# A change to a kernel

A Trainium2 kernel in raw Bass. Each change is traced through the code before it is run; then its result is given, and at the end why.

## The inputs

The reference program's inputs, by name, type and shape:

~~~text
x: int32 [8, 512]
L0_tok_emb: float32 [8000, 256]
L0_attn_global_memory: float32 [1, 16, 64, 16]
L0_attn_conv_w: float32 [256, 256, 4]
L0_attn_conv_b: float32 [256]
L0_attn_mix_w: float32 [512, 256]
L0_attn_mix_b: float32 [256]
L0_attn_out_w: float32 [256, 256]
L0_attn_out_b: float32 [256]
L0_ffn_ln_g: float32 [256]
L0_ffn_ln_b: float32 [256]
L0_ffn_w_qkv: float32 [3072, 256]
L0_ffn_w_lo: float32 [256, 1024]
L0_ffn_rt_q: float32 [2, 256]
L0_ffn_rt_kv: float32 [2, 256]
L0_ffn_qnorm_g: float32 [2, 256]
L0_ffn_cnorm_g: float32 [2, 256]
L0_ffn_null_kv: float32 [2, 2, 16, 1, 64]
L0_ffn_w_q: float32 [2, 1024, 256]
L0_ffn_w_kv: float32 [2, 2048, 256]
L0_ffn_w_out: float32 [2, 256, 1024]
L1_attn_Wq: float32 [256, 512]
L1_attn_bq: float32 [512]
L1_attn_Wk: float32 [256, 512]
L1_attn_bk: float32 [512]
L1_attn_Wv: float32 [256, 512]
L1_attn_bv: float32 [512]
L1_attn_Wg: float32 [256, 512]
L1_attn_bg: float32 [512]
L1_attn_Wo: float32 [512, 256]
L1_attn_bo: float32 [256]
L1_ffn_rw1: float32 [256, 1024]
L1_ffn_rb1: float32 [1024]
L1_ffn_rw2: float32 [1024, 8]
L1_ffn_rb2: float32 [8]
L1_ffn_ew1: float32 [8, 256, 1024]
L1_ffn_eb1: float32 [8, 1024]
L1_ffn_ew2: float32 [8, 1024, 256]
L1_ffn_eb2: float32 [8, 256]
~~~

## The kernel

This version passes the check below. Parts that the changes do not touch are left out, as marked.

~~~python
from contextlib import ExitStack
import concourse.bass as bass
from concourse import mybir
F32 = mybir.dt.float32
I32 = mybir.dt.int32
BF16 = mybir.dt.bfloat16
ALU = mybir.AluOpType
ACT = mybir.ActivationFunctionType
AX = mybir.AxisListType
P = 128
B, T, C = 8, 512, 256
NT = T // P
VOCAB = 8000
LN_EPS = 1e-5
# ... lines 15 to 17 left out
HCOL = 32
# ... lines 19 to 23 left out
class Scope:
# ... lines 25 to 32 left out
    def sb(self, name, shape, dt=F32):
        return self.ctx.enter_context(self.nc.sbuf_tensor(name, shape, dt))
    def ps(self, name, shape, dt=F32):
        return self.ctx.enter_context(self.nc.psum_tensor(name, shape, dt))
    def sem(self, name):
        s = self.ctx.enter_context(self.nc.semaphore(name))
        self.sems.append(s)
        return s
# ... lines 41 to 53 left out
        self.eng, self.sem, self.n = eng, sem, 0
    def step(self, ins):
        self.n += 1
        ins.then_inc(self.sem, 1)
        self.eng.wait_ge(self.sem, self.n)
# ... lines 59 to 68 left out
def rows(dram, b):
    return dram[bass.ds(b, 1)].rearrange("a (t p) c -> p (a t) c", p=P)
def embed(nc, d):
    with Scope(nc) as s:
# ... lines 73 to 77 left out
        added, stored = s.sem("pe_added"), s.sem("h0_stored")
# ... lines 79 to 101 left out
def layer0_attention(nc, d):
    with Scope(nc) as s:
        ident = s.sb("ident1", [P, P])
# ... lines 105 to 115 left out
        eps = s.sb("eps1", [P, 1])
        def two(name, shape, dt=F32):
            return [s.sb(f"{name}_{k}", shape, dt) for k in range(STREAMS)]
        H = two("h1t", [P, NT, C])
        ST = two("st1", [P, NT, 6])
        MV = two("mv1", [P, NT, 2])
        SD = two("sd1", [P, NT])
        RSTD = two("rstd1", [P, NT])
# ... lines 124 to 126 left out
        XP = [f[:, 0:NT * NH * HV].rearrange("p (t h s) -> p t h s", h=NH, s=HV) for f in XPF]
        XS = [f[:, 0:(NT - 1) * NH * HV].rearrange("p (t c) -> p t c", t=NT - 1) for f in XSF]
        GP = [f[:, 0:NH * HV].rearrange("p (h s) -> p h s", s=HV) for f in GPF]
# ... lines 130 to 132 left out
        AT = two("aT", [KS, NH, T], BF16)
        BT = two("bT", [KS, NH, T], BF16)
        XT = two("xT1", [P, 2, T])
        GA = SA
        OV = [a[:, :, :, :].rearrange("p h s d -> p (h s d)")[:, 0:8 * P].bitcast(F32) for a in SA]
        GT = two("gT", [KS, NH, P], BF16)
        MX = two("mx1", [P, NT, NH])
# ... lines 140 to 142 left out
        EX = two("E1", [P, 2, 1024])
        REC = two("rec1", [P, NH])
# ... lines 145 to 150 left out
        CATT = [e[:, 0, 0:4 * P].rearrange("p (c n) -> p c n", n=P) for e in EX]
        Z = [e[:, 0, 512:512 + C] for e in EX]
        GATE = [e[:, 0, 768:768 + C] for e in EX]
        MIXED = [e[:, 1, 0:C] for e in EX]
        MIXT = [e[:, 1, 256:256 + 2 * P].rearrange("p (c n) -> p c n", n=P) for e in EX]
        SC = [e[0:2 * GR, 1, 512:512 + T] for e in EX]
        PSA = [s.ps(f"psA1_{k}", [P, 2, 512]) for k in range(STREAMS)]
        PSO = [s.ps(f"psO1_{k}", [P, 512]) for k in range(STREAMS)]
        PSX = [s.ps(f"psX1_{k}", [P, 512]) for k in range(STREAMS)]
# ... lines 160 to 209 left out
        CONV, TURN, GTURN, LIMIT, SHIFT, DIFF, UNIT = 1, 4, 12, 14, 22, 23, 25
        GATES = UNIT + NH2 + 2
        SCORE = GATES + 5 * NT
        with nc.Fori(0, B // STREAMS) as pair:
            with nc.Block() as block:
# ... lines 215 to 241 left out
                def _(dve):
                    def program(k):
                        w = sig[k]
                        h, st, mv, sd, rstd, xp, gp, mx, rec = H[k], ST[k], MV[k], SD[k], RSTD[k], XP[k], GP[k], MX[k], REC[k]
                        le, lo, ls, gl, bc, z, gate, m = LE[k], LO[k], LS[k], GL[k], BC[k], Z[k], GATE[k], MIXED[k]
                        psA, psO, psX = PSA[k], PSO[k], PSX[k]
# ... lines 248 to 366 left out
                def _(act):
                    def program(k):
                        w = sig[k]
                        psA, psX, xT, catT, mixT, xp = PSA[k], PSX[k], XT[k], CATT[k], MIXT[k], XP[k]
# ... lines 371 to 431 left out
                def _(pe):
                    def program(k):
                        w = sig[k]
                        xp, xs, gp, xT, aT, bT, gT, E = XP[k], XS[k], GP[k], XT[k], AT[k], BT[k], GT[k], EX[k]
                        psA, psO, psX = PSA[k], PSO[k], PSX[k]
# ... lines 437 to 525 left out
                        def values(i):
                            u, half = i // 2, i % 2
                            kind, n = units[u]
                            pe.wait_ge(w.exp_done, i + 1)
                            if half == 0:
                                pe.wait_ge(w.bc_used, 2)
                                if u:
                                    pe.wait_ge(w.ov_ready, u)
                            if u == 1:
                                pe.wait_ge(w.xs_in, 32)
                            for c in range(8):
                                hd = 8 * half + c
                                if kind == "global":
                                    v = GPF[k][:, HV * hd:HV * hd + HCOL]
                                elif n % 2 == 0:
                                    v = XPF[k][:, HV * (NH * (n // 2) + hd):HV * (NH * (n // 2) + hd) + HCOL]
                                else:
                                    v = XSF[k][:, HV * (NH * (n // 2) + hd):HV * (NH * (n // 2) + hd) + HCOL]
                                last = nc.tensor.matmul(psO[HCOL * (hd % 4):HCOL * (hd % 4) + HCOL, P * (hd // 4):P * (hd // 4) + P],
                                                        v, E[:, i % 2, P * c:P * c + P], start=True, stop=True,
                                                        tile_position=(0, HCOL * (hd % 4)))
                            last.then_inc(w.pv_done, 1)
# ... lines 548 to 609 left out
FH, FD = 16, 64
INNER = FH * FD
HP = FH // 2
GR = 2
NW = NT - 1
NQ, NKV, CTX = 64, 256, T - P
# ... lines 616 to 622 left out
def norm_stats(dve, order, src, st, mv, mv_ready, tiles):
    for j in range(tiles):
        last = dve.bn_stats(st[:, j, :], src[:, j, :])
    order.step(last)
    for j in range(tiles):
        last = dve.bn_aggr(mv[:, j, :], st[:, j, :])
    last.then_inc(mv_ready, 1)
def route(nc, d):
    with Scope(nc) as s:
        ident = s.sb("ident_r", [P, P])
# ... lines 633 to 653 left out
        psT = s.ps("psT_r", [P, 512])
        tables_in, rows_in, cleared = s.sem("tables_in"), s.sem("rows_in"), s.sem("rows_cleared")
        dm_ready, ln_ready, exp_ready = s.sem("dm_ready"), s.sem("ln_ready"), s.sem("exp_ready_r")
        kv_ready, pos_ready, posT_psum, posT_ready, stored = [s.sem(n) for n in (
            "kv_ready", "pos_ready", "posT_psum", "posT_ready", "masks_stored")]
        dve_order = s.sem("dve_order_r")
# ... lines 660 to 737 left out
def local_attention(nc, d):
    QUADS = FH // 4
    items = [(n, f) for n in range(NT) for f in range(QUADS)]
    with Scope(nc) as s:
        ident = s.sb("ident3", [P, P])
# ... lines 743 to 749 left out
        eps = s.sb("eps3", [P, 1])
        x = s.sb("x3", [P, NT, C])
        st = s.sb("st3", [P, NT, 6])
        mv = s.sb("mv3", [P, NT, 2])
        sd = s.sb("sd3", [P, NT])
# ... lines 755 to 766 left out
        E = s.sb("E3", [P, 3, 4, 2 * P])
# ... lines 768 to 771 left out
        psT = s.ps("psT3", [P, 2, 512])
        psO = s.ps("psO3", [P, 2, 512])
# ... lines 774 to 777 left out
        S = {n: s.sem(n + "_3") for n in names}
# ... lines 779 to 796 left out
        TURN, VALUE = 2, 3
# ... lines 798 to 806 left out
        with nc.Fori(0, B) as b:
            with nc.Block() as block:
# ... lines 809 to 882 left out
                def _(act):
# ... lines 884 to 896 left out
                    for t in steps:
                        if t < N:
# ... lines 899 to 902 left out
                            for q in range(4):
                                last = nc.scalar.activation(E[:, t % 3, q, 2 * P - w:], sm[:, t % 2, q, 2 * P - w:], ACT.Exp,
                                                            bias=nm[:, t % 2, q:q + 1], scale=FD ** -0.5, accum_out=rs[:, t % 3, q:q + 1])
# ... lines 906 to 916 left out
                def _(pe):
# ... lines 918 to 950 left out
                    def scores(i):
# ... lines 952 to 957 left out
                        for q in range(4):
                            r = slice(FD * (q % 2), FD * (q % 2) + FD)
                            hp = 2 * f + q // 2
                            c0 = 256 * (q // 2) + 256 - w
# ... lines 962 to 975 left out
                    for t in steps:
# ... lines 977 to 991 left out
                        if 0 <= i < N:
# ... lines 993 to 995 left out
                            for half in range(2):
                                pe.wait_ge(et_ready, 2 * i + half + 1)
                                for c in parts:
                                    for q in (2 * half, 2 * half + 1):
                                        hd = 4 * f + q
                                        r = FD * (q % 2)
                                        last = nc.tensor.matmul(psO[r:r + FD, o, P * half:P * half + P], v[:, n - 1 + c, FD * hd:FD * hd + FD],
                                                                eT[:, i % 2, q, c, :], start=(c == parts[0]), stop=(c == 1),
                                                                tile_position=(0, r))
                            last.then_inc(o_psum, 1)
                        if t >= QUADS_DONE and (t - QUADS_DONE) % QUADS == 0:
# ... lines 1007 to 1009 left out
                            for c in range(HP):
                                last = nc.tensor.matmul(psO[:, o, 0:C], atT[:, n % 2, c, :], wlo[:, c, :], start=(c == 0), stop=(c == HP - 1))
                            last.then_inc(y_psum, 1)
            s.clear(S.values())
def grouped_attention(nc, d):
    KEYS = CTX + 1
    QW = NW * NQ
# ... lines 1017 to 1023 stand in the diff
        qg = s.sb("qg4", [P, GR, 2])
        cg = s.sb("cg4", [P, GR, 2])
        nv = s.sb("nv4", [P, GR, HP, FD])
        x = s.sb("x4", [P, NT, C])
        h = s.sb("h4", [P, NT, C])
        loc = s.sb("loc4", [P, NT, C])
        kvb = s.sb("kvb4", [P, GR, KEYS])
        pos = s.sb("pos4", [P, GR, NW])
        cnt = s.sb("cnt4", [P, GR, NW])
# ... lines 1033 to 1040 stand in the diff
        kT = s.sb("kT4", [P, HP, GR, KEYS])
        v = s.sb("v4", [P, GR, NW, INNER])
        sm = s.sb("sm4", [P, 2, KEYS])
        nm = s.sb("nm4", [P, 4])
        rs = s.sb("rs4", [P, 2, HP])
        rr = s.sb("rr4", [P, HP])
        E = s.sb("E4", [P, 4, KEYS])
# ... lines 1048 to 1054 stand in the diff
        psY = s.ps("psY4", [P, 2, 512])
        w_in, set_up = s.sem("w_in4"), s.sem("set_up4")
        names = ("h_in", "ss_ready", "nrm_ready", "u_ready", "oh_ready", "ut_psum", "uct_ready", "uqt_psum", "uqt_ready",
                 "oht_psum", "oht_ready", "q_psum", "q_ready", "k_psum", "k_ready", "v_psum", "v_ready",
                 "s_psum", "nm_ready", "e_ready", "et_psum", "et_ready", "o_psum", "o_used", "on_ready", "ot_psum", "ot_ready",
                 "og_psum", "og_ready", "y_psum", "h_ready", "stored", "dve_order")
        S = {n: s.sem(n + "_4") for n in names}
        (h_in, ss_ready, nrm_ready, u_ready, oh_ready, ut_psum, uct_ready, uqt_psum, uqt_ready, oht_psum, oht_ready,
         q_psum, q_ready, k_psum, k_ready, v_psum, v_ready, s_psum, nm_ready, e_ready, et_psum, et_ready,
         o_psum, o_used, on_ready, ot_psum, ot_ready, og_psum, og_ready, y_psum, h_ready, stored, dve_order) = S.values()
        with nc.Block() as block:
            @block.sync
            def _(sp):
# ... lines 1068 to 1076 left out
                sp.dma_start(sm[:, 0, 0:HP * GR], d["null_k"]).then_inc(w_in, 16)
# ... lines 1078 to 1084 left out
        TURN, VALUE = 2, 3
        NORM, OTURN, OUT, BACK = 4, 5, 6, 7
# ... lines 1087 to 1091 left out
        with nc.Fori(0, B) as b:
            with nc.Block() as block:
                @block.sync
                def _(sp):
                    sp.dma_start(x[:, :, :], rows(d["x1"], b)).then_inc(h_in, 16)
                    sp.dma_start(pos[:, :, :], d["pos"].rearrange("p (g b w) -> p g b w", g=GR, b=B)[:, :, bass.ds(b, 1), :]
                                 .rearrange("p g b w -> p g (b w)")).then_inc(h_in, 16)
                    for g in range(GR):
                        row = d["kvb"].rearrange("(r b) n -> r b n", b=B)[g * NW + NW - 1, bass.ds(b, 1), :]
                        sp.dma_start(kvb[:, g, 1:KEYS], row.to_broadcast([P, CTX])).then_inc(h_in, 16)
                    sp.dma_start(h[:, :, :], rows(d["h1"], b)).then_inc(h_in, 16)
                    sp.dma_start(loc[:, :, :], rows(d["loc"], b)).then_inc(h_in, 16)
                    sp.wait_ge(h_ready, NT)
                    sp.dma_start(rows(d["h2"], b), h[:, :, :]).then_inc(stored, 16)
                    sp.wait_ge(stored, 16)
                @block.vector
                def _(dve):
# ... lines 1109 to 1113 left out
                    dve.sem_inc(ss_ready, 1)
# ... lines 1115 to 1117 left out
                    for j in range(NT):
                        nc.vector.tensor_scalar(x[:, j, :], x[:, j, :], nrm[:, j:j + 1], C ** 0.5, ALU.mult, ALU.mult).then_inc(u_ready, 1)
                    for g in range(GR):
                        for w in range(NW):
                            nc.vector.tensor_scalar(oh[:, g, w, :], iota[:, :], pos[:, g, w:w + 1], None, ALU.is_equal).then_inc(oh_ready, 1)
# ... lines 1123 to 1145 left out
                    for t in steps:
                        if t < N:
# ... lines 1148 to 1155 left out
                            else:
                                nc.vector.tensor_reduce(nm[:, t % 4:t % 4 + 1], psS[:, t % 2, 0:n], AX.X, ALU.min).then_inc(nm_ready, 1)
# ... lines 1158 to 1170 left out
                        u = ended(t, NORM)
                        if u is not None:
                            order.step(nc.vector.reciprocal(rr[:, :], rs[:, u % 2, :]))
                            dve.wait_ge(o_used, HP * (u + 1))
                            nc.vector.tensor_tensor(on[:, u % 2], on[:, u % 2], rr[:, :, None].to_broadcast([P, HP, FD]),
                                                    ALU.mult).then_inc(on_ready, 1)
                        u = ended(t, OUT)
                        if u is not None:
# ... lines 1179 to 1185 stand in the diff
                            j = w + 1
                            dve.wait_ge(y_psum, w + 1)
                            order.step(nc.vector.tensor_tensor(loc[:, j, :], loc[:, j, :], psY[:, 1, C:2 * C], ALU.add))
                            order.step(nc.vector.tensor_scalar(loc[:, j, :], loc[:, j, :], cnt[:, 0, w:w + 1], None, ALU.mult))
                            nc.vector.tensor_tensor(h[:, j, :], h[:, j, :], loc[:, j, :], ALU.add).then_inc(h_ready, 1)
                    nc.vector.tensor_tensor(h[:, 0, :], h[:, 0, :], loc[:, 0, :], ALU.add).then_inc(h_ready, 1)
                @block.scalar
                def _(act):
# ... lines 1194 to 1201 stand in the diff
                        nc.scalar.copy(kT[:, hp, g, 1:KEYS], psS[:, i % 2, 0:CTX]).then_inc(k_ready, 1)
                    for i in range(GR * NW * 2):
                        act.wait_ge(v_psum, i + 1)
                        g, t, c = i // (2 * NW), i // 2 % NW, i % 2
                        nc.scalar.copy(v[:, g, t, 512 * c:512 * c + 512], psT[:, i % 2, :]).then_inc(v_ready, 1)
                    for t in steps:
                        if t < N:
                            w, g, hp = items[t]
# ... lines 1210 to 1221 left out
                        if 0 <= i < N:
# ... lines 1223 to 1226 left out
                            nc.scalar.copy(eT[:, i % 2, 0:n], psT[:, i % 2, 0:n]).then_inc(et_ready, 1)
                        u = ended(t, OTURN)
                        if u is not None:
# ... lines 1230 to 1232 left out
                            nc.scalar.copy(oT[:, u % 2].rearrange("p c n -> p (c n)"), psY[:, 0, :]).then_inc(ot_ready, 1)
                @block.tensor
                def _(pe):
                    pe.wait_ge(u_ready, NT)
                    for c in range(2):
                        for j in range(NW):
                            last = nc.tensor.transpose(psS[:, c, P * j:P * j + P], x[:, j, P * c:P * c + P], ident[:, :])
                        last.then_inc(ut_psum, 1)
                    pe.wait_ge(oh_ready, GR * NW)
                    for g in range(GR):
# ... lines 1243 to 1254 stand in the diff
                    for i in range(GR * HP):
                        g, hp = i // HP, i % HP
                        if i >= 2:
                            pe.wait_ge(q_ready, i - 1)
                        for c in range(2):
                            last = nc.tensor.matmul(psY[:, i % 2, 0:QW], wq[:, g, c, P * hp:P * hp + P], uqT[:, g, c, :],
                                                    start=(c == 0), stop=(c == 1))
# ... lines 1262 to 1276 left out
                    pe.wait_ge(q_ready, GR * HP)
                    pe.wait_ge(k_ready, GR * HP)
                    pe.wait_ge(v_ready, GR * NW * 2)
                    pe.wait_ge(oht_ready, 1)
                    for t in steps:
# ... lines 1282 to 1313 left out
                            last.then_inc(ot_psum, 1)
                        u = ended(t, OUT)
                        if u is not None:
                            pe.wait_ge(ot_ready, u + 1)
                            if u >= 1:
                                pe.wait_ge(og_ready, u)
                            if u >= GR and u % GR == 0:
# ... lines 1321 to 1328 stand in the diff
                            pe.wait_ge(og_ready, u + 1)
                            for g in range(GR):
                                last = nc.tensor.matmul(psY[:, 1, C:2 * C], ohT[:, g, u // GR, :], og[:, g, :], start=(g == 0), stop=(g == GR - 1))
                            last.then_inc(y_psum, 1)
            s.clear(S.values())
D1 = 512
DC = D1 // P
HID = 1024
HC = HID // P
NE, CAP = 8, 1024
NTILE = B * NT
ROWS_E = CAP // P
def layer1_attention(nc, d):
    HG = 4
    with Scope(nc) as s:
        ident = s.sb("ident5", [P, P])
# ... lines 1345 to 1355 left out
        eps = s.sb("eps5", [P, 1])
        def two(name, shape):
            return [s.sb(f"{name}_{k}", shape) for k in range(STREAMS)]
        H = two("h5", [P, NT, C])
        ST = two("st5", [P, NT, 6])
        MV = two("mv5", [P, NT, 2])
        SD = two("sd5", [P, NT])
        RSTD = two("rstd5", [P, NT])
        X = two("x5", [P, NT, C])
        XT = two("xT5", [P, 2, T])
        QKT = two("qkT5", [P, 2, DC, T])
        HT = [q[:, :, :, :].rearrange("p a c t -> p (a c) t") for q in QKT]
        V = two("v5", [P, NT, D1])
        GATE = two("gate5", [P, NT, D1])
        SM = two("sm5", [P, NT, P])
        MX = two("mx5", [P, NT])
        NM = two("nm5", [P, NT])
        RS = two("rs5", [P, NT])
        EX = two("E5", [P, NT, P])
        ET = two("eT5", [P, NT, P])
        AT = two("aT5", [P, NT - 1, 3 * P])
        OG = two("og5", [P, 2, D1])
        OGT = two("ogT5", [P, 2, DC, P])
        LGT = two("lgT5", [P, T])
        LG = two("lg5", [P, NT, NE])
        PSA = [s.ps(f"psA5_{k}", [P, 2, 512]) for k in range(STREAMS)]
        PSX = [s.ps(f"psX5_{k}", [P, 512]) for k in range(STREAMS)]
        PSO = [s.ps(f"psO5_{k}", [P, 512]) for k in range(STREAMS)]
        w_in = s.sem("w_in5")
# ... lines 1385 to 1388 left out
        class Signals:
            def __init__(self, k):
                (self.h_in, self.mv_ready, self.sd_ready, self.xn_ready, self.xt_psum, self.xt_ready, self.qk_psum,
# ... lines 1392 to 1395 left out
                 self.dve_order) = self.all = [s.sem(f"{n}_5_{k}") for n in names]
# ... lines 1397 to 1418 left out
        TURN, QK, DIAG, VG = 1, 3, 11, 12
# ... lines 1420 to 1422 left out
        NORM = MIX + 3 * NT + 1
        TURN2 = NORM + 1
        HIDDEN = TURN2 + 2
        LOGITS = HIDDEN + HC
        with nc.Fori(0, B // STREAMS) as pair:
            with nc.Block() as block:
                @block.sync
                def _(sp):
                    def program(k):
                        w, b = sig[k], pair * STREAMS + k
                        yield 0
                        sp.dma_start(H[k][:, :, :], rows(d["h2"], b)).then_inc(w.h_in, 16)
# ... lines 1435 to 1444 stand in the diff
                    def program(k):
                        w = sig[k]
                        h, x, rstd, v, gate, sm, mx, E, rs, og = H[k], X[k], RSTD[k], V[k], GATE[k], SM[k], MX[k], EX[k], RS[k], OG[k]
                        psA, psX, psO = PSA[k], PSX[k], PSO[k]
                        order = Chain(dve, w.dve_order)
                        def scaled(n):
                            dve.wait_ge(w.sd_ready, n)
                            order.step(nc.vector.reciprocal(rstd[:, :], SD[k][:, :]))
                            dve.wait_ge(w.mv_ready, n)
                            for j in range(NT):
                                nc.vector.tensor_scalar(x[:, j, :], h[:, j, :], MV[k][:, j, 0:1], rstd[:, j:j + 1],
                                                        ALU.subtract, ALU.mult).then_inc(w.xn_ready, 1)
                        def value_or_gate(i):
# ... lines 1458 to 1461 left out
                            nc.vector.tensor_tensor(dst, psA[:, i % 2, :], bvg[:, D1 * a:D1 * a + D1], ALU.add).then_inc(w.vg_used, 1)
# ... lines 1463 to 1474 left out
                        nc.vector.tensor_scalar(NM[k][:, :], mx[:, :], -D1 ** -0.5, None, ALU.mult).then_inc(w.nm_ready, 1)
# ... lines 1476 to 1480 left out
                        nc.vector.tensor_tensor(E[:, :, :], E[:, :, :], rs[:, :, None].to_broadcast([P, NT, P]), ALU.mult).then_inc(w.en_ready, 1)
                        for i in range(3, 2 * NT):
                            yield from value_or_gate(i)
                        for j in range(NT):
# ... lines 1485 to 1489 left out
                            nc.vector.tensor_tensor(og[:, j % 2, :], psO[:, :], gate[:, j, :], ALU.mult).then_inc(w.og_ready, 1)
# ... lines 1491 to 1507 left out
                def _(act):
                    def program(k):
                        w = sig[k]
                        xT, psA, psX, psO = XT[k], PSA[k], PSX[k], PSO[k]
                        yield 0
                        act.wait_ge(w.mv_ready, 1)
                        nc.scalar.activation(SD[k][:, :], MV[k][:, :, 1], ACT.Sqrt, bias=eps[:, 0:1]).then_inc(w.sd_ready, 1)
                        for c in range(2):
                            yield TURN + c + 0.5
                            act.wait_ge(w.xt_psum, c + 1)
                            nc.scalar.copy(xT[:, c, :], psX[:, :]).then_inc(w.xt_ready, 1)
                        for i in range(2 * DC):
                            yield QK + i + 0.5
                            act.wait_ge(w.qk_psum, i + 1)
                            nc.scalar.activation(QKT[k][:, i // DC, i % DC, :], psA[:, i % 2, :], ACT.Identity, bias=bqk[:, i:i + 1]).then_inc(w.qk_ready, 1)
# ... lines 1523 to 1530 left out
                        nc.scalar.copy(ET[k][:, :, :], psX[:, :].rearrange("p (t q) -> p t q", q=P)).then_inc(w.et_ready, 1)
                        for i in range(NT - 1):
# ... lines 1533 to 1535 left out
                            nc.scalar.copy(AT[k][:, i, 0:n], psA[:, i % 2, 0:n]).then_inc(w.a_ready, 1)
# ... lines 1537 to 1539 left out
                        for j in range(NT):
                            yield MIX + 3 * j + 1.5
                            act.wait_ge(w.ogt_psum, j + 1)
                            nc.scalar.copy(OGT[k][:, j % 2], psX[:, :].rearrange("p (c q) -> p c q", q=P)).then_inc(w.ogt_ready, 1)
# ... lines 1544 to 1559 left out
                def _(pe):
                    def program(k):
                        w = sig[k]
                        x, xT, qkT, aT, v, E, og, ogT = X[k], XT[k], QKT[k], AT[k], V[k], EX[k], OG[k], OGT[k]
                        psA, psX, psO = PSA[k], PSX[k], PSO[k]
# ... lines 1565 to 1618 left out
                        def mix(i):
                            if i:
                                pe.wait_ge(w.og_ready, i)
                            else:
                                pe.wait_ge(w.et_ready, 1)
                            for j in range(i):
                                c0 = P * (i - j - 1)
                                nc.tensor.matmul(psO[:, :], aT[:, j, c0:c0 + P], v[:, j, :], start=(j == 0), stop=False)
                            nc.tensor.matmul(psO[:, :], ET[k][:, i, :], v[:, i, :], start=(i == 0), stop=True).then_inc(w.o_psum, 1)
                        yield MIX
                        mix(0)
                        for j in range(NT):
                            yield MIX + 3 * j + 1
                            pe.wait_ge(w.og_ready, j + 1)
# ... lines 1633 to 1650 left out
                        for i in range(HC):
                            yield HIDDEN + i
                            pe.wait_ge(w.xt_ready, 4)
                            if i >= 2:
                                pe.wait_ge(w.hid_ready, i - 1)
                            for c in range(2):
                                last = nc.tensor.matmul(psA[:, i % 2, :], rw1[:, c, P * i:P * i + P], xT[:, c, :], start=(c == 0), stop=(c == 1))
                            last.then_inc(w.hid_psum, 1)
                        yield LOGITS
                        pe.wait_ge(w.hid_ready, HC)
                        for c in range(HC):
                            r = HCOL * (c % HG)
                            last = nc.tensor.matmul(psO[r:r + HCOL, :], rw2[:, c, :], HT[k][:, c, :], start=(c < HG), stop=(c >= HC - HG),
                                                    tile_position=(0, r))
# ... lines 1665 to 1672 left out
def experts(nc, d):
    with Scope(nc) as so:
        put = so.sb("put", [P, 2, NTILE], I32)
# ... lines 1676 to 1680 left out
def dispatch(nc, d, put, get, prob):
    with Scope(nc) as s:
# ... lines 1683 to 1686 left out
        hx = s.sb("hx6", [P, NTILE, C])
# ... lines 1688 to 1690 left out
        zero = s.sb("zero6", [P, NTILE])
        cum = s.sb("cum6", [P, NTILE, NE])
        posn = s.sb("posn6", [P, NTILE, NE])
        v = s.sb("v6", [P, 2, NTILE])
        fi = s.sb("fi6", [P, 2, NTILE])
        ex = s.sb("ex6", [P, NTILE])
        ps1 = s.sb("ps1_6", [P, NTILE])
        keep = s.sb("keep6", [P, NTILE])
# ... lines 1699 to 1728 stand in the diff
                rk = rank[:, None, :].to_broadcast([P, NTILE, NE])
                for c in range(2):
                    order.step(nc.vector.tensor_reduce(v[:, c, :], lg[:, :, :], AX.X, ALU.max))
                    order.step(nc.vector.tensor_tensor(tmp[:, :, :], lg[:, :, :], bc(v[:, c, :]), ALU.is_equal))
                    order.step(nc.vector.tensor_tensor(tmp[:, :, :], tmp[:, :, :], rk, ALU.mult))
                    order.step(nc.vector.tensor_reduce(fi[:, c, :], tmp[:, :, :], AX.X, ALU.max))
                    order.step(nc.vector.tensor_tensor(mk[:, c], rk, bc(fi[:, c, :]), ALU.is_equal))
                    if c == 0:
                        order.step(nc.vector.scalar_tensor_tensor(out=lg[:, :, :], in0=mk[:, 0], scalar=TAKEN, in1=lg[:, :, :],
                                                                  op0=ALU.mult, op1=ALU.add))
                nc.vector.tensor_tensor(m[:, :, :], mk[:, 0], mk[:, 1], ALU.add).then_inc(m_ready, 1)
                nc.vector.tensor_tensor(ex[:, :], v[:, 1, :], v[:, 0, :], ALU.subtract).then_inc(dlt_ready, 1)
                dve.wait_ge(ex_ready, 1)
# ... lines 1742 to 1744 left out
                dve.wait_ge(pref_psum, 1)
# ... lines 1746 to 1751 left out
                for c in range(2):
                    order.step(nc.vector.tensor_tensor(tmp[:, :, :], posn[:, :, :], mk[:, c], ALU.mult))
                    order.step(nc.vector.tensor_reduce(row[:, :], tmp[:, :, :], AX.X, ALU.add))
                    order.step(nc.vector.tensor_scalar(keep[:, :], row[:, :], float(CAP), None, ALU.is_lt))
                    order.step(nc.vector.tensor_tensor(prob[:, c, :], prob[:, c, :], keep[:, :], ALU.mult))
                    order.step(nc.vector.tensor_scalar(row[:, :], row[:, :], float(CAP - 1), None, ALU.min))
                    order.step(nc.vector.tensor_scalar(fl[:, :], fi[:, c, :], -float(CAP), float(NE * CAP), ALU.mult, ALU.add))
                    order.step(nc.vector.tensor_tensor(row[:, :], row[:, :], fl[:, :], ALU.add))
# ... lines 1760 to 1775 stand in the diff
            def _(pe):
                pe.wait_ge(m_ready, 1)
                mm = m[:, :, :].rearrange("p t e -> p (t e)")
                nc.tensor.matmul(psP[:, 0, 0:NTILE * NE], tri[:, :], mm, start=True, stop=True)
# ... lines 1780 to 1793 stand in the diff
        w1 = s.sb("w1_7", [P, 2, 2, HID])
        w2 = s.sb("w2_7", [P, 2, HC, C])
        b1 = s.sb("b1_7", [P, 2, HC])
        b2 = s.sb("b2_7", [P, 2, C])
        xT = s.sb("xT7", [P, 2, 2, 512])
        hT = s.sb("hT7", [P, 2, HC, 512])
        eo = s.sb("eo7", [P, 2, ROWS_E, C])
        psA = s.ps("psA7", [P, 4, 512])
# ... lines 1802 to 1844 stand in the diff
                        pe.wait_ge(xt_ready, 2 * i + 2)
                        for n in range(HC):
# ... lines 1847 to 1853 stand in the diff
                            turn(i + 1)
                        pe.wait_ge(hid_ready, HC * (i + 1))
                        for t in range(4):
                            q = 4 * i + t
# ... lines 1858 to 1864 stand in the diff
                def _(act):
                    def turned(i):
                        for c in range(2):
                            act.wait_ge(xt_psum, 2 * i + c + 1)
                            if i >= 2:
                                act.wait_ge(hid_psum, HC * (i - 1))
                            nc.scalar.copy(xT[:, i % 2, c, :], psX[:, c, :]).then_inc(xt_ready, 1)
                    turned(0)
                    for i, (k, r) in enumerate(blocks):
                        for n in range(HC):
# ... lines 1875 to 1881 stand in the diff
                def _(dve):
# ... lines 1883 to 1889 stand in the diff
        h = s.sb("h8", [P, NTILE, C])
        y = s.sb("y8", [P, 2, NTILE, C])
        h_in, summed, stored = s.sem("h_in_8"), s.sem("summed_8"), s.sem("stored_8")
        order_sem = s.sem("dve_order_8")
        got = [s.kept_sem(f"rows_in_8_{b}") for b in range(B)]
        with nc.Block() as block:
            @block.gpsimd
            def _(pool):
                for t in range(NTILE):
                    for c in range(2):
                        pool.indirect_dma_start(y[:, c, t, :], None, d["eo"][:, :],
                                                bass.IndirectOffsetOnAxis(get[:, c, t:t + 1], 0)).then_inc(got[t // NT], 16)
            @block.vector
            def _(dve):
                dve.wait_ge(h_in, 16 * B)
                order = Chain(dve, order_sem)
                for b in range(B):
# ... lines 1907 to 1911 left out
                    for t in range(NT * b, NT * b + NT):
                        last = nc.vector.scalar_tensor_tensor(out=h[:, t, :], in0=y[:, 1, t, :], scalar=prob[:, 1, t:t + 1], in1=h[:, t, :],
                                                              op0=ALU.mult, op1=ALU.add)
                    last.then_inc(summed, 1)
            @block.sync
            def _(sp):
                for b in range(B):
                    sp.dma_start(h[:, NT * b:NT * b + NT, :], d["h3"][b].rearrange("(t p) c -> p t c", p=P)).then_inc(h_in, 16)
                for b in range(B):
# ... lines 1921 to 1927 stand in the diff
def build(nc, d):
    embed(nc, d)
    layer0_attention(nc, d)
    route(nc, d)
    local_attention(nc, d)
    grouped_attention(nc, d)
    layer1_attention(nc, d)
    experts(nc, d)
def _constants():
# ... lines 1937 to 1946 left out
    step = 1
# ... lines 1948 to 1965 left out
    logk = np.full((P, 1), np.log(min(NKV * 9 / 8, CTX)), f)
    logk[:ROW_KV] = np.log(min(NQ * 9 / 8, P))
    for g in range(GR):
        for w in range(NW):
            r = ROW_KV + g * B * NW + w * B
            valid[r:r + B, P * (w + 1):] = 0
    more = {"tri": (p[:, None] < p[None, :]).astype(f), "rank": np.broadcast_to(np.arange(NE, 0, -1, dtype=f), (P, NE)),
# ... lines 1973 to 1979 stand in the diff
    more["sel"] = sel.reshape(P, 2, 1024)
    return {**more, "pe": pe, "circ": circ.astype(f), "wgt": wgt.astype(f), "ident": np.eye(P, dtype=f)}
def kernel(**inputs):
    import numpy as np
    import concourse.bacc as bacc
    from concourse.bass_utils import run_bass_kernel_spmd as run
    a = {k: np.asarray(v) for k, v in inputs.items()}
# ... lines 1987 to 2022 left out
~~~

## The check

Each version is built for the chip and then run in the instruction-level simulator with its race detector on. The run must end, and the outputs must be finite and agree with the reference within bounds. A version can fail by a data race, a semaphore race, a deadlock, NaN or inf, wrong values, a read of memory that it has not written, or a refusal by the build. The simulator fills memory that was never written with NaN and refuses most reads of bytes that still belong to an earlier tile.

## Change 1, to the kernel above

~~~diff
--- before.py
+++ after.py
@@ -1017,7 +1017,7 @@
     items = [(w, g, hp) for w in range(NW) for g in range(GR) for hp in range(HP)]
     with Scope(nc) as s:
         ident = s.sb("ident4", [P, P])
-        iota = s.sb("iota4", [P, NQ])
+        iota = s.sb("iota4", [P, 2 * NQ])
         wq = s.sb("wq4", [P, GR, 2, INNER])
         wkv = s.sb("wkv4", [P, GR, 2, 2 * INNER])
         wout = s.sb("wout4", [P, GR, HP, C])
@@ -1033,8 +1033,8 @@
         sq = s.sb("sq4", [P, C])
         ss = s.sb("ss4", [P, NT])
         nrm = s.sb("nrm4", [P, NT])
-        oh = s.sb("oh4", [P, GR, NW, NQ])
-        ohT = s.sb("ohT4", [NQ, GR, NW, P])
+        oh = s.sb("oh4", [P, GR, NW, 2 * NQ])
+        ohT = s.sb("ohT4", [P, GR, NW, P])
         ucT = s.sb("ucT4", [P, GR, 2, CTX])
         uqT = s.sb("uqT4", [P, GR, 2, QW])
         qbd = s.sb("qbd4", [P, GR, HP, NW, P])
@@ -1048,7 +1048,7 @@
         eT = s.sb("eT4", [P, 2, CTX])
         on = s.sb("on4", [P, 2, HP, FD])
         oT = s.sb("oT4", [P, 2, HP // 2, P])
-        og = s.sb("og4", [NQ, 2, C])
+        og = s.sb("og4", [P, 2, C])
         psS = s.ps("psS4", [P, 2, 512])
         psT = s.ps("psT4", [P, 2, 512])
         psO = s.ps("psO4", [P, 2, 512])
@@ -1179,7 +1179,7 @@
                             dve.wait_ge(og_psum, u + 1)
                             if u >= 2:
                                 dve.wait_ge(y_psum, u // 2)
-                            nc.vector.tensor_copy(og[:, u % 2, :], psY[0:NQ, 1, 0:C]).then_inc(og_ready, 1)
+                            nc.vector.tensor_copy(og[:, u % 2, :], psY[:, 1, 0:C]).then_inc(og_ready, 1)
                         u = ended(t, BACK)
                         if u is not None and u % GR == GR - 1:
                             w = u // GR
@@ -1194,8 +1194,8 @@
                     act.wait_ge(ss_ready, 1)
                     nc.scalar.activation(nrm[:, :], ss[:, :], ACT.Sqrt).then_inc(nrm_ready, 1)
                     act.wait_ge(oht_psum, 1)
-                    nc.scalar.copy(ohT[:, 0].rearrange("p w n -> p (w n)"), psO[0:NQ, 0, 0:NW * P])
-                    nc.scalar.copy(ohT[:, 1].rearrange("p w n -> p (w n)"), psO[0:NQ, 1, 0:NW * P]).then_inc(oht_ready, 1)
+                    nc.scalar.copy(ohT[:, 0].rearrange("p w n -> p (w n)"), psO[:, 0, 0:NW * P])
+                    nc.scalar.copy(ohT[:, 1].rearrange("p w n -> p (w n)"), psO[:, 1, 0:NW * P]).then_inc(oht_ready, 1)
                     for i in range(GR * HP):
                         g, hp = i // HP, i % HP
                         act.wait_ge(k_psum, i + 1)
@@ -1243,12 +1243,12 @@
                         for c in range(2):
                             for w in range(NW):
                                 c0 = QW * c + NQ * w
-                                last = nc.tensor.matmul(psT[:, g, c0:c0 + NQ], x[:, w + 1, P * c:P * c + P], oh[:, g, w, :],
+                                last = nc.tensor.matmul(psT[:, g, c0:c0 + NQ], x[:, w + 1, P * c:P * c + P], oh[:, g, w, 0:NQ],
                                                         start=True, stop=True)
                         last.then_inc(uqt_psum, 1)
                     for g in range(GR):
                         for w in range(NW):
-                            last = nc.tensor.transpose(psO[0:NQ, g, P * w:P * w + P], oh[:, g, w, :], ident[:, :])
+                            last = nc.tensor.transpose(psO[:, g, P * w:P * w + P], oh[:, g, w, :], ident[:, :])
                     last.then_inc(oht_psum, 1)
                     pe.wait_ge(uqt_ready, GR)
                     pe.wait_ge(uct_ready, 2)
@@ -1321,8 +1321,9 @@
                                 pe.wait_ge(h_ready, u // GR)
                             for c in range(HP // 2):
                                 for a in range(2):
-                                    last = nc.tensor.matmul(psY[0:NQ, 1, 0:C], oT[:, u % 2, c, NQ * a:NQ * a + NQ], wout[:, u % GR, 2 * c + a, :],
-                                                            start=(c == 0 and a == 0), stop=(c == HP // 2 - 1 and a == 1))
+                                    last = nc.tensor.matmul(psY[NQ * a:NQ * a + NQ, 1, 0:C], oT[:, u % 2, c, NQ * a:NQ * a + NQ],
+                                                            wout[:, u % GR, 2 * c + a, :], start=(c == 0), stop=(c == HP // 2 - 1),
+                                                            tile_position=(0, NQ * a))
                             last.then_inc(og_psum, 1)
                         u = ended(t, BACK)
                         if u is not None and u % GR == GR - 1:
@@ -1435,10 +1436,13 @@
                         yield NORM
                         sp.wait_ge(w.h_ready, NT)
                         sp.dma_start(rows(d["h3"], b), H[k][:, :, :]).then_inc(w.stored, 16)
+                        yield TURN2
+                        sp.wait_ge(w.xn_ready, 2 * NT)
+                        sp.dma_start(rows(d["x3"], b), X[k][:, :, :]).then_inc(w.stored, 16)
                         yield LOGITS + 2
                         sp.wait_ge(w.lg_ready, 1)
                         sp.dma_start(d["lg"][:, bass.ds(b, 1)], LG[k][:, None, :, :]).then_inc(w.stored, 16)
-                        sp.wait_ge(w.stored, 32)
+                        sp.wait_ge(w.stored, 48)
                     side_by_side(program)
                 @block.vector
                 def _(dve):
@@ -1699,30 +1703,22 @@
         row = s.sb("row6", [P, NTILE])
         fl = s.sb("fl6", [P, NTILE])
         psP = s.ps("psP6", [P, 2, 512])
-        st = s.sb("st6", [P, NTILE, 6])
-        mv = s.sb("mv6", [P, NTILE, 2])
-        sd = s.sb("sd6", [P, NTILE])
-        eps = s.sb("eps6", [P, 1])
-        in_, x_in, m_ready, pref_psum, ex_ready, sd_ready, var_ready, x_ready, put_ready, order_sem, dlt_ready = [s.sem(n + "_6") for n in (
-            "tables_in", "x_in", "m_ready", "pref_psum", "ex_ready", "sd_ready", "var_ready", "x_ready", "put_ready",
-            "dve_order", "dlt_ready")]
+        in_, m_ready, pref_psum, ex_ready, put_ready, order_sem, dlt_ready = [s.sem(n + "_6") for n in (
+            "tables_in", "m_ready", "pref_psum", "ex_ready", "put_ready", "dve_order", "dlt_ready")]
+        x_in = [s.sem(f"x_in{b}_6") for b in range(B)]
         sent = s.kept_sem("rows_sent")
         with nc.Block() as block:
             @block.sync
             def _(sp):
-                for b in range(B):
-                    sp.dma_start(hx[:, NT * b:NT * b + NT, :], d["h3"][b].rearrange("(t p) c -> p t c", p=P)).then_inc(x_in, 16)
                 for o, i in ((lg[:, :, :], d["lg"].rearrange("p b t e -> p (b t) e")), (tri[:, :], d["tri"]), (rank[:, :], d["rank"])):
                     sp.dma_start(o, i).then_inc(in_, 16)
-                sp.wait_ge(in_, 48)
+                for b in range(B):
+                    sp.dma_start(hx[:, NT * b:NT * b + NT, :], d["x3"][b].rearrange("(t p) c -> p t c", p=P)).then_inc(x_in[b], 16)
             @block.vector
             def _(dve):
                 order = Chain(dve, order_sem)
                 nc.vector.memset(ones[:, :], 1.0)
                 nc.vector.memset(zero[:, :], 0.0)
-                nc.vector.memset(eps[:, :], LN_EPS)
-                dve.wait_ge(x_in, 16 * B)
-                norm_stats(dve, order, hx, st, mv, var_ready, NTILE)
                 dve.wait_ge(in_, 48)
                 def bc(a):
                     return a[:, :, None].to_broadcast([P, NTILE, NE])
@@ -1760,16 +1756,10 @@
                     order.step(nc.vector.tensor_copy(get[:, c, :], row[:, :]))
                     order.step(nc.vector.tensor_scalar(fl[:, :], keep[:, :], -float(2 * NE * CAP), float(2 * NE * CAP), ALU.mult, ALU.add))
                     order.step(nc.vector.tensor_tensor(row[:, :], row[:, :], fl[:, :], ALU.add))
-                    order.step(nc.vector.tensor_copy(put[:, c, :], row[:, :]))
-                dve.sem_inc(put_ready, 1)
-                dve.wait_ge(sd_ready, 1)
-                order.step(nc.vector.reciprocal(sd[:, :], sd[:, :]))
-                for t in range(NTILE):
-                    nc.vector.tensor_scalar(hx[:, t, :], hx[:, t, :], mv[:, t, 0:1], sd[:, t:t + 1], ALU.subtract, ALU.mult).then_inc(x_ready, 1)
+                    nc.vector.tensor_copy(put[:, c, :], row[:, :]).then_inc(put_ready, 1)
+                    dve.wait_ge(put_ready, c + 1)
             @block.scalar
             def _(act):
-                act.wait_ge(var_ready, 1)
-                nc.scalar.activation(sd[:, :], mv[:, :, 1], ACT.Sqrt, bias=eps[:, 0:1]).then_inc(sd_ready, 1)
                 act.wait_ge(dlt_ready, 1)
                 nc.scalar.activation(ex[:, :], ex[:, :], ACT.Exp).then_inc(ex_ready, 1)
             @block.tensor
@@ -1780,14 +1770,16 @@
                 nc.tensor.matmul(psP[:, 1, 0:NTILE * NE], ones[:, :], mm, start=True, stop=True).then_inc(pref_psum, 1)
             @block.gpsimd
             def _(pool):
-                pool.wait_ge(put_ready, 1)
-                for t in range(NTILE):
-                    pool.wait_ge(x_ready, t + 1)
-                    for c in range(2):
+                for c in range(2):
+                    pool.wait_ge(put_ready, c + 1)
+                    for t in range(NTILE):
+                        if c == 0 and t % NT == 0:
+                            pool.wait_ge(x_in[t // NT], 16)
                         pool.indirect_dma_start(d["disp"][:, :], bass.IndirectOffsetOnAxis(put[:, c, t:t + 1], 0), hx[:, t, :], None,
                                                 bounds_check=NE * CAP - 1, oob_is_err=False).then_inc(sent, 16)
                 pool.wait_ge(sent, 32 * NTILE)
 def expert_layers(nc, d):
+    TURN = 4
     with Scope(nc) as s:
         ident = s.sb("ident7", [P, P])
         xd = s.sb("xd7", [P, 2, ROWS_E, C])
@@ -1802,43 +1794,50 @@
         psX = s.ps("psX7", [P, 2, 512])
         psO = s.ps("psO7", [P, 2, 512])
         w_in = s.sem("w_in7")
-        names = ("in0", "in1", "xt_psum", "xt_ready", "hid_psum", "hid_ready", "eo_psum", "eo_ready", "stored")
+        names = ("in0", "in1", "xt_psum", "xt_ready", "hid_psum", "hid_ready", "eo_psum", "eo_ready", "stored0", "stored1")
         S = {n: s.sem(n + "_7") for n in names}
-        in0, in1, xt_psum, xt_ready, hid_psum, hid_ready, eo_psum, eo_ready, stored = S.values()
+        in0, in1, xt_psum, xt_ready, hid_psum, hid_ready, eo_psum, eo_ready, stored0, stored1 = S.values()
         with nc.Block() as block:
             @block.sync
             def _(sp):
                 sp.dma_start(ident[:, :], d["ident"]).then_inc(w_in, 16)
                 sp.wait_ge(w_in, 16)
-        blocks = [(k, r) for k in range(2) for r in range(2)]
-        with nc.Fori(0, NE // 2) as pair:
+        blocks = [(k, r) for k in range(TURN) for r in range(2)]
+        with nc.Fori(0, NE // TURN) as group:
             with nc.Block() as block:
                 @block.sync
                 def _(sp):
-                    for k, sem in ((0, in0), (1, in1)):
-                        e = pair * 2 + k
+                    def load(k):
+                        e, m, sem = group * TURN + k, k % 2, (in0, in1)[k % 2]
+                        if k >= 2:
+                            sp.wait_ge(eo_ready, ROWS_E * (k - 1))
                         def of(t):
                             return t[bass.ds(e, 1)]
-                        sp.dma_start(xd[:, k], of(d["disp"].rearrange("(e n) c -> e n c", e=NE)).rearrange("a (t p) c -> p (a t) c", p=P)).then_inc(sem, 16)
-                        sp.dma_start(w1[:, k], of(d["ew1"]).rearrange("a (c p) n -> p (a c) n", p=P)).then_inc(sem, 16)
-                        sp.dma_start(b1[:, k], of(d["eb1"]).rearrange("a p n -> p (a n)")).then_inc(sem, 16)
-                        sp.dma_start(w2[:, k], of(d["ew2"]).rearrange("a (c p) n -> p (a c) n", p=P)).then_inc(sem, 16)
-                        sp.dma_start(b2[:, k], of(d["eb2"]).to_broadcast([P, C])).then_inc(sem, 16)
-                    for k in range(2):
+                        sp.dma_start(xd[:, m], of(d["disp"].rearrange("(e n) c -> e n c", e=NE)).rearrange("a (t p) c -> p (a t) c", p=P)).then_inc(sem, 16)
+                        sp.dma_start(w1[:, m], of(d["ew1"]).rearrange("a (c p) n -> p (a c) n", p=P)).then_inc(sem, 16)
+                        sp.dma_start(b1[:, m], of(d["eb1"]).rearrange("a p n -> p (a n)")).then_inc(sem, 16)
+                        sp.dma_start(w2[:, m], of(d["ew2"]).rearrange("a (c p) n -> p (a c) n", p=P)).then_inc(sem, 16)
+                        sp.dma_start(b2[:, m], of(d["eb2"]).to_broadcast([P, C])).then_inc(sem, 16)
+                    load(0)
+                    load(1)
+                    for k in range(TURN):
                         sp.wait_ge(eo_ready, ROWS_E * (k + 1))
-                        sp.dma_start(d["eo"].rearrange("(e n) c -> e n c", e=NE)[bass.ds(pair * 2 + k, 1)].rearrange("a (t p) c -> p (a t) c", p=P),
-                                     eo[:, k]).then_inc(stored, 16)
-                    sp.wait_ge(stored, 32)
+                        if k + 2 < TURN:
+                            load(k + 2)
+                        sp.dma_start(d["eo"].rearrange("(e n) c -> e n c", e=NE)[bass.ds(group * TURN + k, 1)].rearrange("a (t p) c -> p (a t) c", p=P),
+                                     eo[:, k % 2]).then_inc((stored0, stored1)[k % 2], 16)
+                    sp.wait_ge(stored0, 16 * TURN // 2)
+                    sp.wait_ge(stored1, 16 * TURN // 2)
                 @block.tensor
                 def _(pe):
                     def turn(i):
                         k, r = blocks[i]
-                        pe.wait_ge(in0 if k == 0 else in1, 80)
+                        pe.wait_ge((in0, in1)[k % 2], 80 * (k // 2 + 1))
                         for c in range(2):
                             if i:
                                 pe.wait_ge(xt_ready, 2 * (i - 1) + c + 1)
                             for t in range(4):
-                                last = nc.tensor.transpose(psX[:, c, P * t:P * t + P], xd[:, k, 4 * r + t, P * c:P * c + P], ident[:, :])
+                                last = nc.tensor.transpose(psX[:, c, P * t:P * t + P], xd[:, k % 2, 4 * r + t, P * c:P * c + P], ident[:, :])
                             last.then_inc(xt_psum, 1)
                     turn(0)
                     for i, (k, r) in enumerate(blocks):
@@ -1847,7 +1846,7 @@
                             if i * HC + n >= 4:
                                 pe.wait_ge(hid_ready, i * HC + n - 3)
                             for c in range(2):
-                                last = nc.tensor.matmul(psA[:, n % 4, :], w1[:, k, c, P * n:P * n + P], xT[:, i % 2, c, :],
+                                last = nc.tensor.matmul(psA[:, n % 4, :], w1[:, k % 2, c, P * n:P * n + P], xT[:, i % 2, c, :],
                                                         start=(c == 0), stop=(c == 1))
                             last.then_inc(hid_psum, 1)
                         if i + 1 < len(blocks):
@@ -1858,7 +1857,7 @@
                             if q >= 2:
                                 pe.wait_ge(eo_ready, q - 1)
                             for n in range(HC):
-                                last = nc.tensor.matmul(psO[:, q % 2, 0:C], hT[:, i % 2, n, P * t:P * t + P], w2[:, k, n, :],
+                                last = nc.tensor.matmul(psO[:, q % 2, 0:C], hT[:, i % 2, n, P * t:P * t + P], w2[:, k % 2, n, :],
                                                         start=(n == 0), stop=(n == HC - 1))
                             last.then_inc(eo_psum, 1)
                 @block.scalar
@@ -1875,7 +1874,7 @@
                             act.wait_ge(hid_psum, i * HC + n + 1)
                             if i >= 2:
                                 act.wait_ge(eo_psum, 4 * (i - 1))
-                            nc.scalar.activation(hT[:, i % 2, n, :], psA[:, n % 4, :], ACT.Relu, bias=b1[:, k, n:n + 1]).then_inc(hid_ready, 1)
+                            nc.scalar.activation(hT[:, i % 2, n, :], psA[:, n % 4, :], ACT.Relu, bias=b1[:, k % 2, n:n + 1]).then_inc(hid_ready, 1)
                         if i + 1 < len(blocks):
                             turned(i + 1)
                 @block.vector
@@ -1883,7 +1882,9 @@
                     for q in range(4 * len(blocks)):
                         k, t = q // ROWS_E, q % ROWS_E
                         dve.wait_ge(eo_psum, q + 1)
-                        nc.vector.tensor_tensor(eo[:, k, t, :], psO[:, q % 2, 0:C], b2[:, k, :], ALU.add).then_inc(eo_ready, 1)
+                        if k >= 2 and t == 0:
+                            dve.wait_ge((stored0, stored1)[k % 2], 16 * (k // 2))
+                        nc.vector.tensor_tensor(eo[:, k % 2, t, :], psO[:, q % 2, 0:C], b2[:, k % 2, :], ALU.add).then_inc(eo_ready, 1)
             s.clear(S.values())
 def combine(nc, d, get, prob):
     with Scope(nc) as s:
@@ -1921,7 +1922,7 @@
                     sp.wait_ge(summed, b + 1)
                     sp.dma_start(d["out"][b].rearrange("(t p) c -> p t c", p=P), h[:, NT * b:NT * b + NT, :]).then_inc(stored, 16)
                 sp.wait_ge(stored, 16 * B)
-SCRATCH = {"h0": (B, T, C), "h1": (B, T, C), "x1": (B, T, C), "loc": (B, T, C), "h2": (B, T, C), "h3": (B, T, C),
+SCRATCH = {"h0": (B, T, C), "h1": (B, T, C), "x1": (B, T, C), "loc": (B, T, C), "h2": (B, T, C), "h3": (B, T, C), "x3": (B, T, C),
            "s": (B, 2 * GR, T), "kvb": (NROW, CTX), "pos": (P, NROW), "lg": (P, B, NT, NE),
            "disp": (NE * CAP, C), "eo": (NE * CAP, C)}
 SCRATCH_KIND = "ExternalOutput"
@@ -1973,7 +1974,7 @@
             "mask": np.where(allowed, 0, NEG).astype(f), "cos": np.cos(freqs),
             "sin": np.stack([-np.sin(freqs), np.sin(freqs)], axis=2), "valid": valid,
             "mneg": np.where(valid > 0, 0, NEG).astype(f), "logk": logk,
-            "iota": np.broadcast_to(np.arange(NQ, dtype=f), (P, NQ))}
+            "iota": np.broadcast_to(np.tile(np.arange(NQ, dtype=f), 2), (P, 2 * NQ))}
     sel = np.zeros((P, NH, P), f)
     for hd in range(NH):
         sel[3 * hd:3 * hd + 3, hd] = 1
~~~

### Trace

1. Hunks in diff order.
- `iota` becomes [P, 128]; `oh` becomes [P, GR, NW, 128]; `ohT` and `og` go from 64 to 128 partitions.
- The `og` copy, the two `ohT` copies and the `oh` transposes use all 128 partitions of `psY` bank 1 and `psO` banks 0 and 1. The gather matmul reads `oh[..., 0:NQ]`.
- The OUT matmuls split `a` into two column tiles at rows 0 and 64.
- layer1: a third store, `X[k]` to `d["x3"]`, and the final wait goes from 32 to 48.
- dispatch: the layer norm is removed, `x_in` becomes eight semaphores, `hx` loads from `x3`, `put_ready` counts to 2, and the scatter loop runs c-outer.
- expert_layers: four experts per iteration over two buffer sets, with `stored0`/`stored1`.
- `SCRATCH` gains `x3`; the `iota` table is tiled twice.

2. One-hot algebra. `oh[:, g, w, :]` compares the tiled iota with `pos`, so columns 0..63 and 64..127 are equal. The transpose [128,128] gives `ohT` whose rows r and r+64 are equal. `og` rows 0..63 hold the a=0 sum and rows 64..127 the a=1 sum. The BACK matmul contracts over 128 rows: one-hot times (sum0 + sum1), the old value. The gather keeps `0:NQ`, so its output width stays 64, matching `c0:c0 + NQ`.

3. Does another reader of `oh` see doubled counts? `cnt` is filled in lines left out (1123 to 1145), so whether it reduces `oh` is not visible. No printed line shows it doing so; this stays a small residual risk.

4. OUT accumulation. c=0: a=0 start on rows 0..63, then a=1 start on rows 64..127; c=1..3 accumulate; stop at c=3. Both groups are open together in bank 1. Does the second start clear the first's bits? The Trainium skill's PSUM page says that the clear covers the bank times only the quadrants written: quadrants 0,1 against 2,3. They are disjoint. Tile position (0, 64a) agrees with the output's start partition, K=128, M=64: legal. Nothing is lost.

5. `psY` bank 1 against Vector, now in all quadrants. OUT(u) waits `og_ready >= u`, so the copy of u-1 is done. For u=2 it also waits `h_ready >= 1`, after the read of columns C:2C for w=0. BACK(1) waits `og_ready >= 2`, so no copy is reading. BACK(1)'s start clears bits, not the data. `og` slot reuse: the u=2 write waits `y_psum >= 1`, u=4 waits 2, after the matmuls that read the slots. Each access is separated by a wait.

6. `psO` for transposes: NW*P = 384 columns fit a bank. ACT waits `oht_psum`, set by the last transpose. The second copy increments `oht_ready` behind the first on ScalarE's strict FIFO, and the attention loop starts after `pe.wait_ge(oht_ready, 1)`. The upper quadrants are written by the transposes before ACT reads them.

7. Space in grouped_attention: growth is 256 B for `iota` and 1536 B for `oh`; narrow tiles already reserve all partitions. The large tiles: wq 16384, wkv 32768, wout 16384, qbd 24576, kT 16448, v 24576, x/h/loc 12288 come to 143424; the rest printed adds about 40000, some 183400 in all against about 212900 usable. It fits.

8. layer1 store. `scaled` adds NT=4 to `xn_ready` per call, so `2 * NT` = 8 means that the second normalisation is complete. Could X be rewritten while the DMA reads? The first later write that is printed is `scaled` in the next iteration, behind SP's wait for 48 = three DMAs of 16. Lines 1491 to 1507 are left out, so a later write there cannot be tested.

9. Can SP's new wait block something? Keys NORM, TURN2 = NORM+1, LOGITS+2 rise. It depends on stream k's own norm, which depends on no later SP work of that stream. A store of the other stream keyed after TURN2 belongs to work also keyed after that norm. No cycle appears.

10. Who writes `x3` before dispatch reads it? Four pairs times two streams write all eight b, layout `(t p) c`, matching the read. The value is (h3 - mean) * rstd, which is what dispatch used to compute. `h3` is still stored for combine.

11. dispatch removal. Waits gone: `x_in` 16*B on Vector, `var_ready`, `sd_ready`, `x_ready`, SP's `in_`. `lg` and `rank` are still guarded by `dve.wait_ge(in_, 48)`. `tri` is read by PE after `m_ready`, itself after that wait. `ones` and `zero` memsets precede chained steps on the same FIFO engine, and each step waits on a later completion, so both are finished before `m_ready`. `eps` and `sd` have no remaining printed reader.

12. `put`: trip c=0 copies, increments to 1, Vector waits 1; trip c=1 gives 2. The WAR on `row` and `fl` is closed by `dve.wait_ge(put_ready, c + 1)`. Pool reads `put[:, 0, ...]` while Vector writes `put[:, 1, :]`: different bytes. `hx`: t=0 waits `x_in[0]`, t=4 `x_in[1]`, t=28 `x_in[7]`, each one DMA of 16; for c=1 all were already met. 64 DMAs give 1024 = `32 * NTILE`. Row order does not matter since valid slots are distinct.

13. Expert loads. load(0), load(1) at once. k=0: SP waits `eo_ready` 8, load(2) overwrites set 0. `eo_ready` 8 follows blocks 0 and 1: their w2 matmuls, hence their ReLUs (b1), w1 matmuls and transposes, and Vector's b2 reads. k=1: 16, load(3) overwrites set 1 after blocks 2, 3. The prefetched turn(2) reads set 1, turn(4) waits for set 0 to reload. Closed.

14. Input semaphores. `turn(4)` waits in0 160, issued in i=3 before block 3's outputs; load(2) needs only block 1's outputs. `turn(6)` in i=5 needs load(3), which needs block 3. No cycle. The waits for 80 at turn(0), turn(1) pass before load(2) is issued, and those at turn(2), turn(3) before load(3), so no later increment can fill them. 160 is ten full DMAs.

15. `eo` reuse: q=16 (k=2, t=0) waits stored0 16; q=24 waits stored1 16. SP issues store 0 after load(2), whose wait is already met. The second store on stored0 comes after `eo_ready` 24, past Vector's wait. Final 32 and 32 equal two stores each. S.values() is cleared with both new names in it.

16. Deeper block counts, i=7: `hT` slot waits eo_psum 24, `xT` slot hid_psum 48, psA hid_ready up to 60, psO eo_ready q-1 = 30: each is reached by earlier work. Expert index group*4+k covers 0..7.

17. Weighing: no printed line yields a fault. The riskiest new access is load(2) over set 0 while the pipeline runs, closed by `sp.wait_ge(eo_ready, ROWS_E * (k - 1))`; the split accumulation is closed by the disjoint quadrants. The remainder is unseen use of `oh` and X. The forecast is a pass.

Verdict before the run: it passes the check (chance of passing: 88 in 100).

### Result

The version passed the check.

## Why change 1 passed

A near version failed with a semaphore race:

~~~text
SemaphoreRace: DVE (I-8984) waits for semaphore $248 stored_7 >= 16, which can be met by SP (I-8120) (incremented it to 16) and also by SP (I-8142) (incremented it to 32): on hardware the wait may pass after either.
~~~

From that version to this one:

~~~diff
--- before.py
+++ after.py
@@ -1795,7 +1795,7 @@
         psO = s.ps("psO7", [P, 2, 512])
         w_in = s.sem("w_in7")
-        names = ("in0", "in1", "xt_psum", "xt_ready", "hid_psum", "hid_ready", "eo_psum", "eo_ready", "stored")
+        names = ("in0", "in1", "xt_psum", "xt_ready", "hid_psum", "hid_ready", "eo_psum", "eo_ready", "stored0", "stored1")
         S = {n: s.sem(n + "_7") for n in names}
-        in0, in1, xt_psum, xt_ready, hid_psum, hid_ready, eo_psum, eo_ready, stored = S.values()
+        in0, in1, xt_psum, xt_ready, hid_psum, hid_ready, eo_psum, eo_ready, stored0, stored1 = S.values()
         with nc.Block() as block:
             @block.sync
@@ -1826,6 +1826,7 @@
                             load(k + 2)
                         sp.dma_start(d["eo"].rearrange("(e n) c -> e n c", e=NE)[bass.ds(group * TURN + k, 1)].rearrange("a (t p) c -> p (a t) c", p=P),
-                                     eo[:, k % 2]).then_inc(stored, 16)
-                    sp.wait_ge(stored, 16 * TURN)
+                                     eo[:, k % 2]).then_inc((stored0, stored1)[k % 2], 16)
+                    sp.wait_ge(stored0, 16 * TURN // 2)
+                    sp.wait_ge(stored1, 16 * TURN // 2)
                 @block.tensor
                 def _(pe):
@@ -1883,5 +1884,5 @@
                         dve.wait_ge(eo_psum, q + 1)
                         if k >= 2 and t == 0:
-                            dve.wait_ge(stored, 16 * (k - 1))
+                            dve.wait_ge((stored0, stored1)[k % 2], 16 * (k // 2))
                         nc.vector.tensor_tensor(eo[:, k % 2, t, :], psO[:, q % 2, 0:C], b2[:, k % 2, :], ALU.add).then_inc(eo_ready, 1)
             s.clear(S.values())
~~~

The weakest place is the reuse of the two `eo` slots. Vector writes `eo[:, 0]` again at q=16 (k=2, t=0), while SP may still be storing expert 0 from it.

In the near version both slots' stores incremented one `stored`, and Vector waited `16 * (k - 1)` = 16. SP issues the k=1 store once `eo_ready` reaches 16, after q=15, and by then Vector's wait need not have passed, nor the k=0 store have completed. The message names this: `stored_7 >= 16` can be met by the increment to 16 and by the one to 32. The I-8120 and I-8142 increments are likely the k=0 and k=1 stores. The rule comes from the message. The Trainium skill's DMA page gives the chip's reason: a DMA's 16 counts arrive engine by engine, so two DMAs in flight on one semaphore can fill it together.

Here `(stored0, stored1)[k % 2]` gives each slot its own semaphore. The second store on `stored0` is issued after `eo_ready` 24, and the second on `stored1` after 32, past Vector's waits at q=16 and q=24. Only one increment can meet each of those waits. The final waits are 32 and 32, two stores each. The loads are ordered by `sp.wait_ge(eo_ready, ROWS_E * (k - 1))`. Behaviour on a chip: not run.

The trace in hindsight. The forecast was right. Step 15 decided it: "The second store on stored0 comes after `eo_ready` 24, past Vector's wait" is the reason the near version lacked, though step 17 ranked load(2) as riskier. Step 7 is false in "kT 16448" and "143424": `CTX` is T - P = 384 and `KEYS` 385, so kT takes 24640 B and the large tiles 151616. Its "about 40000" is 47360, so the total is 198976, not "some 183400"; this is still below about 212,800. Step 10's "Four pairs times two streams" rests on `STREAMS`, which is not printed. Steps 3 and 8 left open the use of `oh` for `cnt` and later writes to X; the pass settles both for the simulator only.

To carry over. When a change adds a wait in mid-stream on a semaphore that DMAs of two buffer slots increment, check whether the second slot's DMA can be in flight before that wait passes and before the DMAs that it counts have completed. One semaphore per slot is safe here because each slot's next DMA is issued only after the wait.
